# A change to a kernel

A Trainium2 kernel in raw Bass. Each change is traced through the code before it is run; then its result is given, and at the end why.

## The inputs

From the reference program:

~~~python
kernel_name = 'mk_prb_d1_jaxref_r8_603534'
_drawn_inputs = setup_inputs
def setup_inputs(seed: int=0):
    np.random.seed(seed)
    _w = jnp.asarray
    def _L0_attn_setup():
        import jax, jax.numpy as jnp
        import numpy as np
        N_HEAD = 16
        MIN_CTX = 32
        FULL_CTX = 128
        def _pruning_ratio(T):
            if T < MIN_CTX:
                return 1.0
            if T >= FULL_CTX:
                return 0.2
            progress = (T - MIN_CTX) / (FULL_CTX - MIN_CTX)
            return 0.5 - 0.3 * progress
        key = jax.random.key(seed)
        ks = jax.random.split(key, 3)
        B, T, C = (2, 256, 128)
        x = jax.random.normal(ks[0], (B, T, C), jnp.float32)
        w_attn = jax.random.normal(ks[1], (3 * C, C), jnp.float32) * 0.02
        b_attn = jnp.zeros((3 * C,), jnp.float32)
        w_proj = jax.random.normal(ks[2], (C, C), jnp.float32) * 0.02
        b_proj = jnp.zeros((C,), jnp.float32)
        return {'x': x, 'w_attn': w_attn, 'b_attn': b_attn, 'w_proj': w_proj, 'b_proj': b_proj}
    _L0_attn_in = _L0_attn_setup()
    def _L0_ffn_setup():
        import jax, jax.numpy as jnp
        import numpy as np
        B, S, D_MODEL, D_FF, E, R, TOP_K = (4, 256, 128, 512, 8, 16, 2)
        key = jax.random.key(seed)
        ks = jax.random.split(key, 9)
        sd = 1.0 / np.sqrt(D_MODEL)
        return {'hidden_states': jax.random.normal(ks[0], (B, S, D_MODEL), jnp.float32), 'wi': jax.random.normal(ks[1], (D_FF, D_MODEL), jnp.float32) * sd, 'bi': jax.random.normal(ks[2], (D_FF,), jnp.float32) * 0.01, 'wo': jax.random.normal(ks[3], (D_MODEL, D_FF), jnp.float32) * (1.0 / np.sqrt(D_FF)), 'bo': jax.random.normal(ks[4], (D_MODEL,), jnp.float32) * 0.01, 'lora_A': jax.random.normal(ks[5], (E, R, D_MODEL), jnp.float32) * sd, 'lora_B': jax.random.normal(ks[6], (E, D_FF, R), jnp.float32) * 0.02, 'gate_w': jax.random.normal(ks[7], (E, D_MODEL), jnp.float32) * sd, 'gate_b': jax.random.normal(ks[8], (E,), jnp.float32) * 0.01}
    _L0_ffn_in = _L0_ffn_setup()
    _d = {'L0_attn_x': _L0_attn_in['x'], 'L0_attn_w_attn': _L0_attn_in['w_attn'], 'L0_attn_b_attn': _L0_attn_in['b_attn'], 'L0_attn_w_proj': _L0_attn_in['w_proj'], 'L0_attn_b_proj': _L0_attn_in['b_proj'], 'L0_ffn_wi': _L0_ffn_in['wi'], 'L0_ffn_bi': _L0_ffn_in['bi'], 'L0_ffn_wo': _L0_ffn_in['wo'], 'L0_ffn_bo': _L0_ffn_in['bo'], 'L0_ffn_lora_A': _L0_ffn_in['lora_A'], 'L0_ffn_lora_B': _L0_ffn_in['lora_B'], 'L0_ffn_gate_w': _L0_ffn_in['gate_w'], 'L0_ffn_gate_b': _L0_ffn_in['gate_b']}
    _x0 = _d['L0_attn_x']
    _d['L0_attn_x'] = jax.random.normal(jax.random.fold_in(jax.random.key(seed), 1), (8, 512, 128), dtype=_x0.dtype)
    del _x0
    return _d
def setup_inputs(seed=0):
    import zlib
    import numpy as np
    out = dict(_drawn_inputs(seed))
    spreads = {'L0_attn_b_attn': (0.0, 0.531), 'L0_attn_b_proj': (0.0, 0.1)}
    factors = {'L0_attn_w_attn': 8.0,
     'L0_attn_w_proj': 3.586,
     'L0_ffn_bi': 8.0,
     'L0_ffn_bo': 6.371,
     'L0_ffn_gate_b': 23.412}
    for name, (base, spread) in spreads.items():
        noise = np.random.default_rng([zlib.crc32(name.encode()), seed]).standard_normal(out[name].shape)
        drawn = base * np.exp(spread * noise) if base else spread * noise
        out[name] = jnp.asarray(drawn.astype(out[name].dtype))
    for name, factor in factors.items():
        out[name] = (out[name] * factor).astype(out[name].dtype)
    return out
~~~

## The kernel

This version passes the check below. Parts that the changes do not touch are left out, as marked.

~~~python
from contextlib import ExitStack
import concourse.bass as bass
from concourse import mybir
F32 = mybir.dt.float32
BF16 = mybir.dt.bfloat16
ALU = mybir.AluOpType
ACT = mybir.ActivationFunctionType
# ... lines 8 to 13 stand in the diff
NF = FF // P
KEEP = max(1, int(T * 0.2)) - 1
SCALE = 1.0 / HD ** 0.5
EPS = 1e-5
BIG = 1.0e30
MARK = -3.0e38
FAST = 2
SLACK = 8 * FAST
HALVINGS = 8
REACH = 1.25
AIM = KEEP - SLACK / 2 + 0.5
PADS = SLACK
ROUNDS = -(-KEEP // 8)
WIDE = PADS + T
VW = HD + 1
# ... lines 29 to 31 left out
ROWS = 96
UNITS = [(a, h, 4 // w) for a, w in ((0, 1), (1, 2), (2, 4), (3, 4)) for h in range(0, NH, 4 // w)]
NU = len(UNITS)
LAST = [max(u for u in range(NU) if UNITS[u][0] == a) for a in range(NA)]
HEADS_TO = [sum(x[2] for x in UNITS[:u + 1]) for u in range(NU)]
OFF = [P * a * (a + 1) // 2 for a in range(NA + 1)]
FOFF = [sum(T - P * x for x in range(c)) for c in range(NA + 1)]
NS_RING, NT_RING, NM_RING = 3, 2, 2
# ... lines 40 to 55 stand in the diff
        jobs = [(-1, (name, 0), "act") for name in SETUP_JOBS] if setup else []
# ... lines 57 to 63 stand in the diff
        for i, (t, key, who) in enumerate(jobs):
            self.at.setdefault(t, []).append(key)
# ... lines 66 to 74 left out
def build(nc, x, w_attn, b_attn, w_proj, b_proj, wi, bi, wo, bo, lora_a, lora_b, gate_w, gate_b, out):
    ctx = ExitStack()
    with ctx:
# ... lines 78 to 82 left out
        ident16 = sb("ident16", [P, P], BF16)
        ones = sb("ones", [P, T])
        later = sb("later", [P, 2, T])
        causal = sb("causal", [P, P])
        minus_half = sb("minus_half", [P, NA])
# ... lines 88 to 107 left out
        wi_t = sb("wi_t", [C, FF])
        wo_t = sb("wo_t", [P, NF, C])
        b_t = sb("b_t", [NE * R, FF])
        a_t = sb("a_t", [C, NE * R])
# ... lines 112 to 116 left out
        xs = sb("xs", [P, 2, NA, C])
        stats = sb("stats", [P, NA, 6])
        mv = sb("mv", [P, NA, 2])
        var = sb("var", [P, NA])
        rstd = sb("rstd", [P, NA])
        xn = sb("xn", [P, NA, C])
        xnt = sb("xnt", [C, 2, T])
        qk32 = sb("qk32", [P, 2, T])
        parts = sb("parts", [P, 2, 3, T], BF16)
        qs = sb("qs", [ROWS, 2, NH, T], BF16)
        ks = sb("ks", [ROWS, 2, NH, T], BF16)
        va = sb("va", [P, 2, NA, NH * VW])
        s0 = sb("s0", [P, FOFF[NA]])
        ft = sb("ft", [P, FOFF[NA]])
        nf = sb("nf", [P, OFF[NA]])
        work = sb("work", [P, NA, WIDE])
        junk = sb("junk", [P, 2, T], BF16)
        greatest = sb("greatest", [P, NA])
        halves = sb("halves", [P, HALVINGS, NA])
        cut = sb("cut", [P, NA])
        above = sb("above", [P, NA])
# ... lines 138 to 140 left out
        flag = sb("flag", [1, 1])
# ... lines 142 to 148 left out
        top8 = sb("top8", [P, NA, 8])
        mask = sb("mask", [P, 2, OFF[NA]])
        logit = sb("logit", [P, NA, NE])
        less = sb("less", [P, NA, NE + 1])
        expd = sb("expd", [P, NA, NE + 1])
        eq = sb("eq", [P, NA, NE])
        tie = sb("tie", [P, NA, NE])
        hot = sb("hot", [P, 2, NA, NE])
        best = sb("best", [P, 4, NA])
        den = sb("den", [P, NA])
        vsum = sb("vsum", [P, 2, NA])
        rest = sb("rest", [P, 2, T])
        hot_x = sb("hot_x", [P, 2, 2, NA, NE * R], BF16)
# ... lines 162 to 165 left out
        down = sb("down", [P, NA, C])
# ... lines 167 to 174 left out
        ps_s = [bank(f"ps_s{i}") for i in range(NS_RING)]
# ... lines 176 to 184 left out
        w_in, x_in, const, w_prep = s["w_in"], s["x_in"], s["const"], s["w_prep"]
        scored, masked, shifted, turned = s["scored"], s["masked"], s["shifted"], s["turned"]
        weighed, summed, normed = s["weighed"], s["summed"], s["normed"]
        m_full, act_read, dve_read = s["m_full"], s["act_read"], s["dve_read"]
        varred, rooted, xn_done, split, stacked = s["varred"], s["rooted"], s["xn_done"], s["split"], s["stacked"]
        less_done, exp_done, hot_done, hot_wide = s["less_done"], s["exp_done"], s["hot_done"], s["hot_wide"]
        scanned, nf_done, selected, mask_done = s["scanned"], s["nf_done"], s["selected"], s["mask_done"]
        h_sum, stored = s["h_sum"], s["stored"]
        dve_chain, pool_chain, act_chain, sel = s["dve_chain"], s["pool_chain"], s["act_chain"], s["sel"]
        zeroed, halved, counted, rested, parted = s["zeroed"], s["halved"], s["counted"], s["rested"], s["parted"]
        again = s["again"]
        x_d = x.rearrange("b (a p) c -> b p a c", p=P)
# ... lines 197 to 204 stand in the diff
                eng.wait_ge(m_full, full(name, k))
            def wait_read(eng, name, k):
                who, n = plan.reads[name, k]
                eng.wait_ge(act_read if who == "act" else dve_read, n)
            def m_bank(name, k):
                return ps_m[plan.place[name, k] % NM_RING]
            with nc.Block() as block:
# ... lines 212 to 218 stand in the diff
                def _(sp):
                    if setup:
                        sp.dma_start(xs[:, 0, :, :], x_d[0]).then_inc(x_in, 16)
                        sp.dma_start(raw_attn, w_attn.rearrange("(t p) c -> p t c", p=P)).then_inc(w_in, 16)
                        sp.dma_start(raw_wi, wi.rearrange("(f p) c -> p f c", p=P)).then_inc(w_in, 16)
                        sp.dma_start(raw_wo, wo).then_inc(w_in, 16)
# ... lines 225 to 227 left out
                        sp.dma_start(raw_a, lora_a.rearrange("e r c -> (e r) c")).then_inc(w_in, 16)
                        sp.dma_start(raw_wp, w_proj).then_inc(w_in, 16)
                        sp.dma_start(raw_gate[:, :], gate_w).then_inc(w_in, 16)
                        sp.dma_start(raw_bi[:, :], bi.rearrange("(f p) -> f p", p=P)).then_inc(w_in, 16)
                        sp.dma_start(raw_bqk[:, :], b_attn[0:2 * P].rearrange("(t p) -> t p", p=P)).then_inc(w_in, 16)
                        sp.dma_start(bias_row[:, 0:P], b_attn[2 * P:3 * P].rearrange("(o p) -> o p", o=1))\
                            .then_inc(w_in, 16)
# ... lines 235 to 250 stand in the diff
                                sp.wait_ge(split, 2 * k + t + 1)
                                stack, part = ((qs, Q_PART), (ks, K_PART))[t]
                                for j in range(len(part)):
                                    sp.dma_start(stack[8 * j:8 * j + 8, into(k), :, :], parts[:, t, part[j], :])\
# ... lines 255 to 260 stand in the diff
                        store(sp, steps - 1, 1)
                        sp.wait_ge(stored, 32 * steps)
                    sp.wait_ge(stacked, 192 * preps)
                @block.gpsimd
                def _(pool):
                    chain = [0]
                    def link(ins):
                        chain[0] += 1
                        ins.then_inc(pool_chain, 1)
                        pool.wait_ge(pool_chain, chain[0])
                    if setup:
# ... lines 272 to 279 left out
                        for j in range(2):
                            link(nc.gpsimd.affine_select(out=later[:, j, :], in_=later[:, j, :], compare_op=ALU.is_gt,
                                                         fill=0.0, base=0, pattern=[[1, T]], channel_multiplier=-1))
                        link(nc.gpsimd.affine_select(out=later[:, 0, :], in_=later[:, 0, :], compare_op=ALU.is_gt,
                                                     fill=0.0, base=0, pattern=[[0, T]], channel_multiplier=1))
                        link(nc.gpsimd.memset(causal[:, :], 0.0))
                        link(nc.gpsimd.affine_select(out=causal[:, :], in_=causal[:, :], compare_op=ALU.is_ge,
                                                     fill=-BIG, base=0, pattern=[[-1, P]], channel_multiplier=1))
                        link(nc.gpsimd.iota(query[:, :], pattern=[[P, NA]], base=1, channel_multiplier=1,
                                            allow_small_or_imprecise_dtypes=True))
# ... lines 290 to 295 stand in the diff
                            a, h0, g = UNITS[o]
                            w = P * (a + 1)
                            for j in range(g):
                                col = ar[:, t % NA_RING, w * j:w * j + w]
# ... lines 300 to 336 stand in the diff
                                    wait_read(pool, f"h{f}1", k)
                                    if f == 0 and k >= 1:
                                        wait_full(pool, "down", k - 1)
                                    nc.gpsimd.tensor_tensor(hsum[:, f, :], h[:, 2 * (f % 2), :], h[:, 2 * (f % 2) + 1, :],
                                                            ALU.add).then_inc(h_sum, 1)
                @block.scalar
                def _(act):
                    chain = [0]
                    def link(ins):
                        chain[0] += 1
                        ins.then_inc(act_chain, 1)
# ... lines 348 to 350 left out
                    if setup:
# ... lines 352 to 370 left out
                        copy(bqk_col[:, 0:1], m[:, 268:269], "small", 0, False, scale=SCALE)
# ... lines 372 to 377 stand in the diff
                            if plan.reads[name, n][0] != "act":
# ... lines 379 to 412 left out
                        if 0 <= u < NU * steps:
                            a, h0, g = UNITS[u % NU]
                            act.wait_ge(turned, u + 1)
                            if u >= NP_RING:
                                act.wait_ge(summed, u - NP_RING + 1)
# ... lines 418 to 446 stand in the diff
                        i_place = plan.place[name, n]
                        if i_place >= NM_RING:
                            wait_read(pe, *plan.last[i_place - NM_RING])
# ... lines 450 to 498 left out
                        elif name == "flag":
                            pe.wait_ge(sel, n + 1)
                            last = nc.tensor.matmul(m[0:1, 0:NA], ones[:, 0:1], bad[:, 0, :], start=True, stop=True)
                        elif name[0] == "f":
                            a = int(name[1])
                            pe.wait_ge(scanned, NA * (n + 1))
                            for j in range(a + 1):
# ... lines 506 to 522 stand in the diff
                                                    skip_group_check=(j == 1))
                        elif name == "down":
# ... lines 525 to 543 left out
                        last.then_inc(m_full, 1)
                    def score(u):
                        k, o = divmod(u, NU)
                        a, h0, g = UNITS[o]
                        w = P * (a + 1)
                        if o == 0 and k >= 1:
                            pe.wait_ge(stacked, 192 * k)
                        if u >= NS_RING:
# ... lines 552 to 559 stand in the diff
                        a, h0, g = UNITS[o]
                        pe.wait_ge(shifted, NH * NA * k + HEADS_TO[o])
                        if u >= NT_RING:
                            pe.wait_ge(weighed, u - NT_RING + 1)
                        for j in range(g * (a + 1)):
                            last = nc.tensor.transpose(ps_t[u % NT_RING][:, P * j:P * j + P],
                                                       ar[:, u % NA_RING, P * j:P * j + P], ident[:, :])
                        last.then_inc(turned, 1)
                    def weigh(u):
                        k, o = divmod(u, NU)
                        a, h0, g = UNITS[o]
                        pe.wait_ge(weighed, u + 1)
                        if h0 == 0 and NA * k + a >= 1:
                            pe.wait_ge(normed, NA * k + a)
                        for j in range(g):
                            hh = h0 + j
# ... lines 576 to 582 stand in the diff
                            fill(name, 0)
                    for t in range(end):
                        for name, n in plan.at.get(t, []):
                            fill(name, n)
# ... lines 587 to 593 left out
                def _(dve):
                    chain = [0]
                    def link(ins):
                        chain[0] += 1
                        ins.then_inc(dve_chain, 1)
                        dve.wait_ge(dve_chain, chain[0])
# ... lines 600 to 621 left out
                    def moments(n):
                        c = into(n)
                        dve.wait_ge(x_in, 16 * (n + 1))
                        for a in range(NA):
                            last = nc.vector.bn_stats(stats[:, a, :], xs[:, c, a, :])
                            last.then_inc(dve_chain, 1)
                            chain[0] += 1
                        dve.wait_ge(dve_chain, chain[0])
                        for a in range(NA):
                            nc.vector.bn_aggr(mv[:, a, :], stats[:, a, :]).then_inc(dve_chain, 1)
                            chain[0] += 1
                        dve.wait_ge(dve_chain, chain[0])
                        nc.vector.tensor_scalar(var[:, :], mv[:, :, 1], EPS, None, ALU.add).then_inc(varred, 1)
                    def normalise(n):
                        dve.wait_ge(rooted, n + 1)
                        if n >= 1:
                            wait_full(dve, "xt", n - 1)
                        for a in range(NA):
                            nc.vector.tensor_scalar(xn[:, a, :], xs[:, into(n), a, :], mv[:, a, 0:1], rstd[:, a:a + 1],
                                                    ALU.subtract, ALU.mult).then_inc(xn_done, 1)
# ... lines 642 to 670 left out
                    def share(n):
                        dve.wait_ge(exp_done, n + 1)
                        link(nc.vector.tensor_reduce(den[:, :], expd[:, :, 0:NE], AX, ALU.add))
                        link(nc.vector.reciprocal(den[:, :], den[:, :]))
                        c = into(n)
                        link(nc.vector.tensor_scalar(vsum[:, c, :], expd[:, :, NE:NE + 1].rearrange("p a o -> p (a o)"),
                                                     1.0, None, ALU.add))
                        link(nc.vector.tensor_tensor(vsum[:, c, :], vsum[:, c, :], den[:, :], ALU.mult))
# ... lines 679 to 694 left out
                    def search_start(n):
                        dve.wait_ge(dve_read, plan.reads[f"f{NA - 1}", n][1])
                        link(nc.vector.tensor_tensor(step_to[:, :], greatest[:, :], reach[:, :], ALU.mult))
                        for r in range(HALVINGS):
                            link(nc.vector.tensor_scalar(halves[:, r, :], step_to[:, :], 0.5 ** (r + 1), None, ALU.mult))
                        nc.vector.tensor_copy(cut[:, :], halves[:, 0, :]).then_inc(halved, 1)
                    def search_count(n, r):
# ... lines 702 to 706 left out
                        for a in (0, 1):
                            w = P * (a + 1)
                            chain[0] += 1
                            nc.vector.tensor_scalar(work[:, a, PADS:PADS + w], nf[:, OFF[a]:OFF[a + 1]], cut[:, a:a + 1],
                                                    None, ALU.is_lt, ALU.add, accum_out=above[:, a:a + 1])\
                                .then_inc(dve_chain, 1)
                    def search_step(n, r):
                        dve.wait_ge(dve_chain, chain[0])
                        dve.wait_ge(counted, 2 * HALVINGS * n + 2 * (r + 1))
                        link(nc.vector.tensor_tensor(step_to[:, :], above[:, :], few[:, :], ALU.is_ge))
# ... lines 717 to 723 stand in the diff
                        for a in range(NA):
                            chain[0] += 1
# ... lines 726 to 731 stand in the diff
                                                            in1=count[:, :], op0=ALU.mult, op1=ALU.add))
                        link(nc.vector.tensor_scalar(bad[:, 1, :], bad[:, 1, :], KEEP - SLACK - 0.5, None, ALU.is_lt))
                        nc.vector.tensor_tensor(bad[:, 0, :], bad[:, 0, :], bad[:, 1, :], ALU.add).then_inc(sel, 1)
                        link(nc.vector.tensor_scalar(count[:, :], count[:, :], SLACK - KEEP, None, ALU.add))
                        link(nc.vector.tensor_tensor(pads01[:, :, :], pad_no[:, :, :],
# ... lines 737 to 759 stand in the diff
                        dve.wait_ge(dve_read, plan.reads["flag", n][1])
                        link(nc.vector.tensor_copy(flag_i[:, :], flag[:, :]))
                        failed = dve.value_load(flag_i[0:1, 0:1])
                        with dve.If(failed > 0):
                            dve.sem_clear(again)
                            nc.vector.memset(work[:, :, 0:PADS], MARK).then_inc(again, 1)
                            dve.wait_ge(again, 1)
                            nc.vector.memset(work[:, :, 0:8 * ROUNDS - KEEP], 1.0e37).then_inc(again, 1)
# ... lines 768 to 780 left out
                    def penalties():
                        for a in range(NA):
                            data = work[:, a, PADS:PADS + P * (a + 1)]
                            nc.vector.tensor_scalar(data, data, MARK / 2, -BIG, ALU.is_gt, ALU.mult).then_inc(selected, 1)
                    for t in range(end):
                        k, o = divmod(t, NU)
                        for name, n in plan.at.get(t, []):
# ... lines 788 to 790 left out
                            if name == "v":
# ... lines 792 to 795 left out
                                elif n >= 1:
                                    dve.wait_ge(summed, NU * n)
# ... lines 798 to 803 left out
                            elif name == "gate":
                                route(n)
                            elif name[0] == "s":
# ... lines 807 to 813 stand in the diff
                                if n >= 1 and a == 0:
                                    dve.wait_ge(mask_done, NA * n)
                                nc.vector.tensor_scalar(nf[:, OFF[a]:OFF[a + 1]], m[:, 0:P * (a + 1)], -1.0, None,
                                                        ALU.mult, ALU.min, accum_out=greatest[:, a:a + 1])\
                                    .then_inc(dve_read, 1)
                            elif name[0:4] == "mask":
# ... lines 820 to 824 left out
                                nc.vector.tensor_tensor(zm[:, j, :], m[:, :], z[:, :], ALU.mult).then_inc(dve_read, 1)
                            elif name == "down":
# ... lines 827 to 834 stand in the diff
                                wait_full(dve, name, n)
                                wait_read(dve, "down", n)
# ... lines 837 to 842 left out
                        if k < steps:
                            a, h0, g = UNITS[o]
# ... lines 845 to 848 left out
                            if h0 == 0 and k >= 1:
                                dve.wait_ge(mask_done, NA * (k - 1) + a + 1)
# ... lines 851 to 857 stand in the diff
                                if t == NU * kk + LAST[a] + LAG_P:
                                    dve.wait_ge(summed, NU * kk + LAST[a] + 1)
                                    if kk >= 1:
                                        wait_full(dve, f"yt{a}", kk - 1)
                                    o3 = ps_o[:, 0:NH * VW].rearrange("p (h d) -> p h d", d=VW)
                                    link(nc.vector.reciprocal(rec[:, :].rearrange("p (h o) -> p h o", o=1),
                                                              o3[:, :, HD:VW]))
                                    nc.vector.tensor_tensor(
# ... lines 866 to 897 stand in the diff
    import numpy as _np
# ... lines 899 to 911 left out
~~~

## The check

Each version is built for the chip and then run in the instruction-level simulator with its race detector on. The run must end, and the outputs must be finite and agree with the reference within bounds. A version can fail by a data race, a semaphore race, a deadlock, NaN or inf, wrong values, a read of memory that it has not written, or a refusal by the build. The simulator fills memory that was never written with NaN and refuses most reads of bytes that still belong to an earlier tile.

## Change 1, to the kernel above

~~~diff
--- before.py
+++ after.py
@@ -8,6 +8,7 @@
 AX = mybir.AxisListType.X
 P = 128
 B, T, C = 8, 512, 128
+STEPS = 4
 NH, HD = 16, 8
 NA = T // P
 FF, NE, R = 512, 8, 16
@@ -40,16 +41,22 @@
 NA_RING, NP_RING = 6, 4
 LAG_T, LAG_P = 3, 6
 TAIL = 12
-HIDDEN_AT = (12, 19, 25, 31)
-FFN_JOBS = [("z", 1, "act"), ("mask0", 5, "dve"), ("mask1", 9, "dve")] + \
+HIDDEN_AT = (14, 18, 22, 26)
+FFN_JOBS = [("z", 1, "act"), ("mask0", 2, "dve"), ("mask1", 3, "dve")] + \
     [(f"h{f}{j}", HIDDEN_AT[f] + j, "act") for f in range(NF) for j in range(2)] + \
-    [("down", 37, "dve")]
+    [("down", 31, "dve")]
 ATT_JOBS = [(f"yt{a}", LAST[a] + LAG_P + 2, "act") for a in range(NA)] + \
     [("proj0", 39, "dve"), ("proj1", LAST[3] + LAG_P + 4, "dve")]
-PREP_JOBS = [("xt", 2, "act"), ("q", 3, "act"), ("k", 4, "act"), ("v", 7, "dve"), ("gate", 8, "dve")] + \
-    [(f"s{c}", 11 + c, "dve") for c in range(NA)] + [(f"f{a}", 15 + a, "dve") for a in range(NA)] + \
-    [("flag", 38, "dve")]
-SEARCH_AT = 20
+EARLY_JOBS = [("xt", 2, "act"), ("q", 3, "act"), ("k", 4, "act"), ("gate", 8, "dve")]
+LATE_JOBS = [(f"s{c}", c, "dve") for c in range(NA)] + [("v", 4, "dve")] + \
+    [(f"f{a}", 5 + a, "dve") for a in range(NA)] + [("flag", 31, "dve")]
+AHEAD = 10
+SEARCH_AT = 9
+MARK_AT = SEARCH_AT + 2 * HALVINGS
+def early_at(n):
+    return NU * n - AHEAD if n else 0
+def late_at(n):
+    return NU * n + 5 if n else 11
 SETUP_JOBS = ["w_attn", "w_in", "w_out", "lora_b", "small", "rows"]
 class Plan:
     def __init__(self, steps, preps, setup):
@@ -57,7 +64,8 @@
         for k in range(steps):
             jobs += [(NU * k + o, (name, k), who) for name, o, who in FFN_JOBS + ATT_JOBS]
         for n in range(preps):
-            jobs += [(NU * n + o, (name, n), who) for name, o, who in PREP_JOBS]
+            jobs += [(early_at(n) + o, (name, n), who) for name, o, who in EARLY_JOBS]
+            jobs += [(late_at(n) + o, (name, n), who) for name, o, who in LATE_JOBS]
         jobs.sort(key=lambda x: x[0])
         self.at, self.number, self.place, self.reads, self.last = {}, {}, {}, {}, []
         counts = {"act": 0, "dve": 0}
@@ -197,8 +205,12 @@
         out_d = out.rearrange("b (a p) c -> b p a c", p=P)
         def run_block(i, steps, preps, setup=False):
             plan = Plan(steps, preps, setup)
-            into = (lambda n: 0) if setup else (lambda n: 1 - n)
-            end = NU * max(steps, preps) + (TAIL if steps else 0)
+            into = (lambda n: 0) if setup else (lambda n: (n + 1) % 2)
+            end = NU * max(steps, preps) + TAIL
+            def early(t):
+                return [(n, t - early_at(n)) for n in range(preps) if t >= early_at(n)]
+            def late(t):
+                return [(n, t - late_at(n)) for n in range(preps) if t >= late_at(n)]
             def full(name, k):
                 return plan.number[name, k] + 1
             def wait_full(eng, name, k):
@@ -212,7 +224,7 @@
                 def store(sp, k, part):
                     wait_read(sp, ("proj0", "proj1")[part], k)
                     lo, hi = ((0, NA - 1), (NA - 1, NA))[part]
-                    b = i * 2 + k
+                    b = i * STEPS + k
                     sp.dma_start(out_d[bass.ds(b, 1), :, lo:hi, :].rearrange("o p a c -> p (o a) c"),
                                  res[:, lo:hi, :]).then_inc(stored, 16)
                 @block.sync
@@ -235,16 +247,20 @@
                         sp.dma_start(bias_row[:, P:P + NE], gate_b.rearrange("(o p) -> o p", o=1)).then_inc(w_in, 16)
                         sp.dma_start(bp_row[:, :], b_proj.rearrange("(o p) -> o p", o=1)).then_inc(w_in, 16)
                         sp.dma_start(bo_row[:, :], bo.rearrange("(o p) -> o p", o=1)).then_inc(w_in, 16)
+                    def fetch(n):
+                        if n >= 1:
+                            wait_read(sp, "down", n - 1)
+                        b = i * STEPS + (1 + n)
+                        if n == STEPS - 1:
+                            b = (B - STEPS) - i * (B - STEPS)
+                        sp.dma_start(xs[:, into(n), :, :],
+                                     x_d[bass.ds(b, 1)].rearrange("o p a c -> p (o a) c")).then_inc(x_in, 16)
+                    if not setup:
+                        fetch(0)
                     for k in range(max(steps, preps)):
                         if k < preps:
-                            if not setup:
-                                if k >= 1:
-                                    wait_read(sp, "down", k - 1)
-                                b = i * 2 + (1 + k)
-                                sp.dma_start(xs[:, into(k), :, :],
-                                             x_d[bass.ds(b, 1)].rearrange("o p a c -> p (o a) c")).then_inc(x_in, 16)
                             for t in range(2):
-                                if t == 0 and k >= 1 and not setup:
+                                if t == 0 and k >= 1:
                                     sp.wait_ge(scored, NU * k)
                                 if setup:
                                     sp.wait_ge(zeroed, 2)
@@ -255,6 +271,8 @@
                                         .then_inc(stacked, 16)
                         if k >= 1 and steps:
                             store(sp, k - 1, 1)
+                        if not setup and k + 1 < preps:
+                            fetch(k + 1)
                         if k < steps:
                             store(sp, k, 0)
                     if steps:
@@ -290,6 +308,39 @@
                         link(nc.gpsimd.iota(pad_no[:, :, :], pattern=[[0, NA], [1, PADS]], base=0, channel_multiplier=0,
                                             allow_small_or_imprecise_dtypes=True))
                         nc.gpsimd.memset(va[:, :, :, :], 1.0).then_inc(const, 1)
+                    def pool_early(n, e):
+                        if e == 0:
+                            pool.wait_ge(varred, n + 1)
+                            if setup:
+                                pool.wait_ge(pool_chain, chain[0])
+                            nc.gpsimd.tensor_tensor(rstd[:, :], var[:, :], minus_half[:, :], ALU.pow).then_inc(rooted, 1)
+                        if e in (4, 5):
+                            j = e - 4
+                            wait_read(pool, ("q", "k")[j], n)
+                            nc.gpsimd.tensor_tensor(rest[:, j, :], qk32[:, j, :], parts[:, j, 0, :], ALU.subtract)\
+                                .then_inc(rested, 1)
+                        if e in (6, 7):
+                            j = e - 6
+                            pool.wait_ge(parted, 2 * n + j + 1)
+                            nc.gpsimd.tensor_tensor(parts[:, j, 2, :], rest[:, j, :], parts[:, j, 1, :], ALU.subtract)\
+                                .then_inc(split, 1)
+                    def pool_late(n, e):
+                        if 5 <= e < 5 + NA:
+                            a = e - 5
+                            wait_read(pool, f"f{a}", n)
+                            edge = nf[:, OFF[a] + P * a:OFF[a + 1]]
+                            nc.gpsimd.tensor_tensor(edge, edge, causal[:, :], ALU.add).then_inc(nf_done, 1)
+                        if MARK_AT + 7 <= e < MARK_AT + 7 + NA:
+                            a = e - MARK_AT - 7
+                            pool.wait_ge(selected, NA * n + a + 1)
+                            edge = work[:, a, PADS + P * a:PADS + P * a + P]
+                            link(nc.gpsimd.affine_select(out=edge, in_=edge, compare_op=ALU.not_equal, fill=0.0,
+                                                         base=0, pattern=[[-1, P]], channel_multiplier=1))
+                            if not setup:
+                                pool.wait_ge(masked, NH * NA * n)
+                            nc.gpsimd.tensor_tensor(mask[:, into(n), OFF[a]:OFF[a + 1]], nf[:, OFF[a]:OFF[a + 1]],
+                                                    work[:, a, PADS:PADS + P * (a + 1)], ALU.add)\
+                                .then_inc(mask_done, 1)
                     for t in range(end):
                         k, o = divmod(t, NU)
                         if k < steps:
@@ -300,37 +351,10 @@
                                 pool.wait_ge(masked, NH * NA * k + HEADS_TO[o] - g + j + 1)
                                 nc.gpsimd.tensor_scalar(col, col, -1.0, mx[:, t % NA_RING, j:j + 1], ALU.mult, ALU.add)\
                                     .then_inc(shifted, 1)
-                        if k < preps and o == 0:
-                            pool.wait_ge(varred, k + 1)
-                            if setup:
-                                pool.wait_ge(pool_chain, chain[0])
-                            nc.gpsimd.tensor_tensor(rstd[:, :], var[:, :], minus_half[:, :], ALU.pow).then_inc(rooted, 1)
-                        if k < preps and o in (4, 5):
-                            j = o - 4
-                            wait_read(pool, ("q", "k")[j], k)
-                            nc.gpsimd.tensor_tensor(rest[:, j, :], qk32[:, j, :], parts[:, j, 0, :], ALU.subtract)\
-                                .then_inc(rested, 1)
-                        if k < preps and o in (6, 7):
-                            j = o - 6
-                            pool.wait_ge(parted, 2 * k + j + 1)
-                            nc.gpsimd.tensor_tensor(parts[:, j, 2, :], rest[:, j, :], parts[:, j, 1, :], ALU.subtract)\
-                                .then_inc(split, 1)
-                        if k < preps and 15 <= o < 15 + NA:
-                            a = o - 15
-                            wait_read(pool, f"f{a}", k)
-                            edge = nf[:, OFF[a] + P * a:OFF[a + 1]]
-                            nc.gpsimd.tensor_tensor(edge, edge, causal[:, :], ALU.add).then_inc(nf_done, 1)
-                        if k < preps and o == 40:
-                            for a in range(NA):
-                                pool.wait_ge(selected, NA * k + a + 1)
-                                edge = work[:, a, PADS + P * a:PADS + P * a + P]
-                                link(nc.gpsimd.affine_select(out=edge, in_=edge, compare_op=ALU.not_equal, fill=0.0,
-                                                             base=0, pattern=[[-1, P]], channel_multiplier=1))
-                                if not setup:
-                                    pool.wait_ge(masked, NH * NA * k)
-                                nc.gpsimd.tensor_tensor(mask[:, into(k), OFF[a]:OFF[a + 1]], nf[:, OFF[a]:OFF[a + 1]],
-                                                        work[:, a, PADS:PADS + P * (a + 1)], ALU.add)\
-                                    .then_inc(mask_done, 1)
+                        for n, e in early(t):
+                            pool_early(n, e)
+                        for n, e in late(t):
+                            pool_late(n, e)
                         if k < steps:
                             for f in range(NF):
                                 if o == dict((n, q) for n, q, _ in FFN_JOBS)[f"h{f}1"] + 1:
@@ -372,6 +396,31 @@
                         copy(bqk_col[:, 1:2], m[:, 269:270], "small", 0)
                         wait_full(act, "rows", 0)
                         copy(bias_b[:, :], m_bank("rows", 0)[:, 0:P + NE], "rows", 0)
+                    def act_early(n, e):
+                        if e == 9:
+                            act.wait_ge(less_done, n + 1)
+                            nc.scalar.activation(expd[:, :, :], less[:, :, :], ACT.Exp).then_inc(exp_done, 1)
+                            if n >= 1:
+                                wait_full(act, "mask1", n - 1)
+                            for j in range(2):
+                                nc.scalar.activation(
+                                    hot_x[:, into(n), j].rearrange("p a (e r) -> p (a e) r", r=R),
+                                    hot[:, j].rearrange("p a (e o) -> p (a e) o", o=1).to_broadcast([P, NA * NE, R]),
+                                    ACT.Identity).then_inc(hot_wide, 1)
+                        if e in (5, 6):
+                            j = e - 5
+                            act.wait_ge(rested, 2 * n + j + 1)
+                            nc.scalar.activation(parts[:, j, 1, :], rest[:, j, :], ACT.Identity).then_inc(parted, 1)
+                    def act_late(n, e):
+                        if SEARCH_AT <= e < MARK_AT and (e - SEARCH_AT) % 2 == 0:
+                            r = (e - SEARCH_AT) // 2
+                            act.wait_ge(halved, (HALVINGS + 1) * n + r + 1)
+                            if r == 0:
+                                act.wait_ge(nf_done, NA * (n + 1))
+                            for a in (2, 3):
+                                nc.scalar.activation(junk[:, a - 2, 0:P * (a + 1)], nf[:, OFF[a]:OFF[a + 1]], ACT.Sign,
+                                                     bias=cut[:, a:a + 1], scale=-1.0, accum_out=above[:, a:a + 1])\
+                                    .then_inc(counted, 1)
                     for t in range(end):
                         k, o = divmod(t, NU)
                         for name, n in plan.at.get(t, []):
@@ -418,29 +467,10 @@
                             w = P * (a + 1) * g
                             nc.scalar.activation(pr[:, u % NP_RING, 0:w], ps_t[u % NT_RING][:, 0:w], ACT.Exp, scale=-1.0)\
                                 .then_inc(weighed, 1)
-                        if k < preps and o == 9:
-                            act.wait_ge(less_done, k + 1)
-                            nc.scalar.activation(expd[:, :, :], less[:, :, :], ACT.Exp).then_inc(exp_done, 1)
-                            if k >= 1 and not setup:
-                                wait_full(act, "mask1", k - 1)
-                            for j in range(2):
-                                nc.scalar.activation(
-                                    hot_x[:, into(k), j].rearrange("p a (e r) -> p (a e) r", r=R),
-                                    hot[:, j].rearrange("p a (e o) -> p (a e) o", o=1).to_broadcast([P, NA * NE, R]),
-                                    ACT.Identity).then_inc(hot_wide, 1)
-                        if k < preps and o in (5, 6):
-                            j = o - 5
-                            act.wait_ge(rested, 2 * k + j + 1)
-                            nc.scalar.activation(parts[:, j, 1, :], rest[:, j, :], ACT.Identity).then_inc(parted, 1)
-                        if k < preps and SEARCH_AT <= o < SEARCH_AT + 2 * HALVINGS and (o - SEARCH_AT) % 2 == 0:
-                            r = (o - SEARCH_AT) // 2
-                            act.wait_ge(halved, (HALVINGS + 1) * k + r + 1)
-                            if r == 0:
-                                act.wait_ge(nf_done, NA * (k + 1))
-                            for a in (2, 3):
-                                nc.scalar.activation(junk[:, a - 2, 0:P * (a + 1)], nf[:, OFF[a]:OFF[a + 1]], ACT.Sign,
-                                                     bias=cut[:, a:a + 1], scale=-1.0, accum_out=above[:, a:a + 1])\
-                                    .then_inc(counted, 1)
+                        for n, e in early(t):
+                            act_early(n, e)
+                        for n, e in late(t):
+                            act_late(n, e)
                 @block.tensor
                 def _(pe):
                     def fill(name, n):
@@ -506,17 +536,17 @@
                                 at = FOFF[j] + P * (a - j)
                                 last = nc.tensor.transpose(m[:, P * j:P * j + P], ft[:, at:at + P], ident[:, :])
                         elif name == "z":
-                            last = nc.tensor.matmul(m[:, :], a_t[:, :], xnt[:, n, :], start=True, stop=True)
+                            last = nc.tensor.matmul(m[:, :], a_t[:, :], xnt[:, n % 2, :], start=True, stop=True)
                         elif name[0:4] == "mask":
                             j = int(name[4])
                             for a in range(NA):
-                                last = nc.tensor.matmul(m[:, P * a:P * a + P], hot_x[:, n, j, a, :], ident16[:, :],
+                                last = nc.tensor.matmul(m[:, P * a:P * a + P], hot_x[:, n % 2, j, a, :], ident16[:, :],
                                                         start=True, stop=True)
                         elif name[0] == "h":
                             f, j = int(name[1]), int(name[2])
                             wait_read(pe, f"mask{j}", n)
                             if j == 0:
-                                nc.tensor.matmul(m[:, :], wi_t[:, P * f:P * f + P], xnt[:, n, :], start=True, stop=False)
+                                nc.tensor.matmul(m[:, :], wi_t[:, P * f:P * f + P], xnt[:, n % 2, :], start=True, stop=False)
                             else:
                                 wait_read(pe, f"h{f}0", n)
                             last = nc.tensor.matmul(m[:, :], b_t[:, P * f:P * f + P], zm[:, j, :], start=False, stop=True,
@@ -552,8 +582,8 @@
                             kk, oo = divmod(u - NS_RING, NU)
                             pe.wait_ge(masked, NH * NA * kk + HEADS_TO[oo])
                         for j in range(g):
-                            last = nc.tensor.matmul(ps_s[u % NS_RING][:, w * j:w * j + w], qs[:, k, h0 + j, P * a:P * a + P],
-                                                    ks[:, k, h0 + j, 0:w], start=True, stop=True)
+                            last = nc.tensor.matmul(ps_s[u % NS_RING][:, w * j:w * j + w], qs[:, k % 2, h0 + j, P * a:P * a + P],
+                                                    ks[:, k % 2, h0 + j, 0:w], start=True, stop=True)
                         last.then_inc(scored, 1)
                     def turn(u):
                         k, o = divmod(u, NU)
@@ -576,7 +606,7 @@
                             for c in range(a + 1):
                                 at = P * ((a + 1) * j + c)
                                 last = nc.tensor.matmul(ps_o[:, VW * hh:VW * hh + VW], pr[:, u % NP_RING, at:at + P],
-                                                        va[:, k, c, VW * hh:VW * hh + VW], start=(c == 0), stop=(c == a))
+                                                        va[:, k % 2, c, VW * hh:VW * hh + VW], start=(c == 0), stop=(c == a))
                         last.then_inc(summed, 1)
                     if setup:
                         for name in SETUP_JOBS:
@@ -717,7 +747,7 @@
                         link(nc.vector.scalar_tensor_tensor(out=step_to[:, :], in0=step_to[:, :], scalar=-0.5,
                                                             in1=halves[:, r, :], op0=ALU.add, op1=ALU.mult))
                         nc.vector.tensor_tensor(cut[:, :], cut[:, :], step_to[:, :], ALU.add).then_inc(halved, 1)
-                    def search_end(n):
+                    def under_threshold(n):
                         dve.wait_ge(halved, (HALVINGS + 1) * (n + 1))
                         link(nc.vector.scalar_tensor_tensor(out=cut[:, :], in0=all_low[:, :], scalar=-BIG / 10,
                                                             in1=cut[:, :], op0=ALU.mult, op1=ALU.add))
@@ -726,6 +756,7 @@
                             nc.vector.tensor_scalar(work[:, a, PADS:PADS + P * (a + 1)], nf[:, OFF[a]:OFF[a + 1]],
                                                     cut[:, a:a + 1], None, ALU.is_ge, ALU.add,
                                                     accum_out=count[:, a:a + 1]).then_inc(dve_chain, 1)
+                    def in_reach():
                         dve.wait_ge(dve_chain, chain[0])
                         link(nc.vector.tensor_scalar(bad[:, 0, :], count[:, :], KEEP + 0.5, None, ALU.is_gt))
                         link(nc.vector.scalar_tensor_tensor(out=bad[:, 1, :], in0=all_low[:, :], scalar=1000.0,
@@ -737,23 +768,23 @@
                                                      count[:, :].rearrange("p (a o) -> p a o", o=1)
                                                      .to_broadcast([P, NA, PADS]), ALU.is_lt))
                         link(nc.vector.tensor_scalar(work[:, :, 0:PADS], pads01[:, :, :], 3.1e38, MARK, ALU.mult, ALU.add))
+                    def marks():
                         for a in range(NA):
                             chain[0] += 1
                             data = work[:, a, PADS:PADS + P * (a + 1)]
                             nc.vector.scalar_tensor_tensor(out=data, in0=data, scalar=MARK, in1=nf[:, OFF[a]:OFF[a + 1]],
                                                            op0=ALU.mult, op1=ALU.add).then_inc(dve_chain, 1)
                         dve.wait_ge(dve_chain, chain[0])
-                    def rounds():
-                        for _ in range(FAST):
-                            for a in range(NA):
-                                chain[0] += 1
-                                nc.vector.max(top8[:, a, :], work[:, a, 0:PADS + P * (a + 1)]).then_inc(dve_chain, 1)
-                            for a in range(NA):
-                                dve.wait_ge(dve_chain, chain[0] - (NA - 1) + a)
-                                row = work[:, a, 0:PADS + P * (a + 1)]
-                                nc.vector.match_replace(row, top8[:, a, :], row, MARK).then_inc(dve_chain, 1)
-                            chain[0] += NA
-                            dve.wait_ge(dve_chain, chain[0])
+                    def one_round():
+                        for a in range(NA):
+                            chain[0] += 1
+                            nc.vector.max(top8[:, a, :], work[:, a, 0:PADS + P * (a + 1)]).then_inc(dve_chain, 1)
+                        for a in range(NA):
+                            dve.wait_ge(dve_chain, chain[0] - (NA - 1) + a)
+                            row = work[:, a, 0:PADS + P * (a + 1)]
+                            nc.vector.match_replace(row, top8[:, a, :], row, MARK).then_inc(dve_chain, 1)
+                        chain[0] += NA
+                        dve.wait_ge(dve_chain, chain[0])
                     def rounds_from_scratch(n):
                         wait_full(dve, "flag", n)
                         nc.vector.tensor_reduce(flag[:, :], m_bank("flag", n)[0:1, 0:NA], AX, ALU.add).then_inc(dve_read, 1)
@@ -807,7 +838,6 @@
                                 forget(n, int(name[1]))
                             elif name == "flag":
                                 rounds_from_scratch(n)
-                                penalties()
                             elif name[0] == "f":
                                 a = int(name[1])
                                 wait_full(dve, name, n)
@@ -827,8 +857,8 @@
                                 wait_full(dve, name, n)
                                 for a in range(NA):
                                     ins = nc.vector.scalar_tensor_tensor(
-                                        out=down[:, a, :], in0=m[:, P * a:P * a + P], scalar=vsum[:, n, a:a + 1],
-                                        in1=xs[:, n, a, :], op0=ALU.mult, op1=ALU.add)
+                                        out=down[:, a, :], in0=m[:, P * a:P * a + P], scalar=vsum[:, n % 2, a:a + 1],
+                                        in1=xs[:, n % 2, a, :], op0=ALU.mult, op1=ALU.add)
                                 ins.then_inc(dve_read, 1)
                             elif name[0:4] == "proj":
                                 lo, hi = ((0, NA - 1), (NA - 1, NA))[int(name[4])]
@@ -851,7 +881,7 @@
                             for j in range(g):
                                 nc.vector.tensor_tensor_reduce(
                                     out=ar[:, t % NA_RING, w * j:w * j + w], in0=ps_s[t % NS_RING][:, w * j:w * j + w],
-                                    in1=mask[:, k, OFF[a]:OFF[a + 1]], scale=1.0, scalar=MARK, op0=ALU.add, op1=ALU.max,
+                                    in1=mask[:, k % 2, OFF[a]:OFF[a + 1]], scale=1.0, scalar=MARK, op0=ALU.add, op1=ALU.max,
                                     accum_out=mx[:, t % NA_RING, j:j + 1]).then_inc(masked, 1)
                         for kk in range(steps):
                             for a in range(NA):
@@ -866,32 +896,38 @@
                                         y[:, a, :, :], o3[:, :, 0:HD],
                                         rec[:, :].rearrange("p (h o) -> p h o", o=1).to_broadcast([P, NH, HD]), ALU.mult)\
                                         .then_inc(normed, 1)
-                        if k < preps:
-                            if o == 0:
-                                moments(k)
+                        for n, e in early(t):
+                            if e == 0:
+                                moments(n)
                                 if setup:
                                     constants()
-                            if o == 1:
-                                normalise(k)
-                            if o == 10:
-                                share(k)
-                            if o == SEARCH_AT - 1:
-                                search_start(k)
-                            if SEARCH_AT <= o < SEARCH_AT + 2 * HALVINGS:
-                                (search_step if (o - SEARCH_AT) % 2 else search_count)(k, (o - SEARCH_AT) // 2)
-                            if o == SEARCH_AT + 2 * HALVINGS:
-                                search_end(k)
-                            if o == SEARCH_AT + 2 * HALVINGS + 1:
-                                rounds()
+                            if e == 1:
+                                normalise(n)
+                            if e == 10:
+                                share(n)
+                        for n, e in late(t):
+                            if e == SEARCH_AT - 1:
+                                search_start(n)
+                            if SEARCH_AT <= e < MARK_AT:
+                                (search_step if (e - SEARCH_AT) % 2 else search_count)(n, (e - SEARCH_AT) // 2)
+                            if e == MARK_AT:
+                                under_threshold(n)
+                            if e == MARK_AT + 1:
+                                in_reach()
+                            if e == MARK_AT + 2:
+                                marks()
+                            if MARK_AT + 3 <= e < MARK_AT + 3 + FAST:
+                                one_round()
+                            if e == 32:
+                                penalties()
             with nc.Block() as clear:
                 @clear.sync
                 def _(sp):
                     for one in s.values():
                         sp.sem_clear(one)
         run_block(0, 0, 1, setup=True)
-        with nc.Fori(0, B // 2 - 1) as i:
-            run_block(i, 2, 2)
-        run_block(B // 2 - 1, 2, 1)
+        with nc.Fori(0, B // STEPS) as i:
+            run_block(i, STEPS, STEPS)
 _INS = ['L0_attn_x', 'L0_attn_w_attn', 'L0_attn_b_attn', 'L0_attn_w_proj', 'L0_attn_b_proj', 'L0_ffn_wi', 'L0_ffn_bi',
         'L0_ffn_wo', 'L0_ffn_bo', 'L0_ffn_lora_A', 'L0_ffn_lora_B', 'L0_ffn_gate_w', 'L0_ffn_gate_b']
 def kernel(**inputs):
~~~

### Trace

1. Hunks in order.
- Constants: `STEPS = 4`, job tables split into `EARLY_JOBS` and `LATE_JOBS`, `SEARCH_AT = 9`, `MARK_AT = 25`, `early_at`, `late_at`.
- Plan: places of the `ps_m` ring.
- run_block: `into` becomes `(n + 1) % 2`, `end` always has TAIL.
- SP: `fetch`, `x_in`, `xs`, batch index, output index `i * STEPS + k`.
- Pool: `pool_early`, `pool_late`, with mask building one block per trip.
- Act: `act_early`, `act_late`.
- PE: slots of `xnt`, `hot_x`, `qs`, `ks`, `va` indexed modulo 2.
- DVE: `search_end` and `rounds` cut up, `penalties` moved, slots of `vsum`, `xs`, `mask` modulo 2.
- Driver: `Fori(0, 2)` with four steps and four preps.

2. Numbers. UNITS has 4 + 8 + 16 + 16 = 44 entries, so NU = 44 and LAST = [3, 11, 27, 43]. Early starts: 0, 34, 78, 122. Late starts: 11, 49, 93, 137. `end` is 188 in the loop and 56 in setup. The last late action is e = 35, at t = 172 in the loop and t = 46 in setup. The last job is proj1 of step 3, at 132 + 53 = 185. All lie below `end`.

3. Batches. Prep n fetches `i*4 + 1 + n`. For n = 3, `b = (B - STEPS) - i * (B - STEPS)` gives 4 at i = 0 and 0 at i = 1. Both are in range, and the second feeds nothing. Prep 3 lands in slot 0, where step 0 of the next trip reads. Prep 0 lands in slot 1 for step 1. Outputs are 0..3 and 4..7, so every batch is stored once. The build must accept an integer minus a loop expression, which is not shown but ordinary.

4. Does `fetch` overwrite `xs` too soon? Fetch n writes slot (n+1)%2, last read by down of step n-1. `wait_read(sp, "down", n - 1)` closes it. Down n-1 is at offset 31, and `moments(n)` waits `x_in` at offset 34. In SP's iteration n-1 the fetch stands after the stacks of prep n-1 and after `store(n-2, 1)`, whose proj1 is at offset 9. No cycle appears. Fetch n follows a DVE instruction later than the previous `x_in` wait, so only one fetch is in flight on that semaphore.

5. `xnt`: xt of prep n is copied at offset 36 of step n-1 into the slot that z and h of step n-1 read. Those matmuls are at 1 to 27. The skill page on TensorE says matmuls complete in program order, and Act waits for xt's `m_full`, so the reads have ended. V of prep n reads the slot at 44n + 9, before xt of n+2.

6. `qs` and `ks`: stacks of prep n write the slot that step n-1 scores from. `sp.wait_ge(scored, NU * k)` closes it, and PE reaches score(44n-1) without those DMAs. `score(44n)` waits `stacked >= 192n`, which prep n-1 provides. Could prep n's increments meet that wait? They can now arrive around it, since split n comes at 44n-4 and 44n-3. They could substitute for missing ones only if prep n-1's DMAs were unfinished when prep n rewrites `parts`. The `parts` guard is in left-out lines (q copy or s fill). Either form drains prep n-1 first, as s of prep n-1 is at least 26 trips earlier. Nothing printed shows a fault, though this closes less firmly than the rest.

7. `va`: V of prep n is at 44n + 9 and waits `summed >= 44n`. `weigh(44n-1)` is issued at 44n + 5, after `normed` for the block before, so the wait can end. Had V stayed in the early list at 44n-3, DVE would have waited for its own later `normed`. Moving it to late avoids that.

8. `hot_x` and `vsum`: Act writes `hot_x` at 44n-1, after `wait_full(act, "mask1", n - 1)`, whose job is at 44(n-1) + 3. `share(n)` at 44n writes the `vsum` slot that down n-1 read on the same DVE queue at offset 31. Its read was signalled and SP waited for it before the fetch whose `x_in` DVE then awaited. Ordered.

9. Search. f3 is at e = 8, and `search_start` runs later in the same trip. Act counts at e = 9, 11, ..., 23, DVE steps at 10, ..., 24. `halved` reaches 9 per prep, matching `(HALVINGS + 1) * (n + 1)`. `under_threshold` is e = 25, `in_reach` 26, `marks` 27, rounds 28 and 29, flag job 31, penalties 32. PE's flag waits `sel`, given at 26. At each cut in `search_end` and `rounds`, the piece before ends in a link or a wait on `chain[0]`, or the piece after begins with such a wait, so work interposed between them only raises the count.

10. Mask, the tight place: prep 0 has penalties at t = 43 and pool masks at 43, 44, 45, 46. DVE at t = 44 waits `mask_done >= 1`. Pool at t = 43 first shifts unit 43, whose `masked` precedes penalties on DVE, then waits `selected`, then builds mask 0. DVE can proceed, and Pool's shift of unit 44 comes after. Mask 1 is built at 44 and wanted at 48, mask 2 at 45 and wanted at 56, mask 3 at 46 and wanted at 72. Later preps have 37 to 40 of the preceding step. Overwrite of `mask` is held by `masked >= 64n`. `nf` and `work` of prep n are held by `mask_done >= 4n` at f0: for n = 1 that is t = 54 against 46.

11. PSUM ring of two. The printed h1 has `start=False` and waits for h0's read, so the pair shares a bank. Two other jobs between them would block. Step 0: h00 (14), s3 (14), h01 (15): one. h10 (18), f2 (18), h11 (19), then yt1 and f3: one, because step jobs are appended before prep jobs and the sort is stable. Steady steps: f3 is at 13 and yt1 sorts after h11, so none. At t = 42 the order is flag 0, then gate 1, on all engines alike. At 44k + 36 it is flag k, then xt k+1. Yt3 (51) follows `normed` at 49, proj1 (53) follows it, and both keep order with s2 and v.

12. Setup. V moved after the s jobs, so its wait on `const`, if any, no longer precedes them. `normalise` waits `rooted`, and Pool issues that power after `pool.wait_ge(pool_chain, chain[0])`, so the linked constants exist. In setup only V has to be ordered after the `va` memset.

13. `res`, `down`, `hsum`: down is at 31, after proj1 of the previous step at 9. Hidden sums are at 16, 20, 24, 28, before 31. Final `stored` is 32 * 4 = 128, two stores per step. Consistent.

14. Weighing. No certain fault was found. Residual risks are slot indices or waits in left-out lines and the `stacked` wait of step 6. The riskiest new access is Pool's mask build for step 1 at t = 43 to 46, closed by `dve.wait_ge(mask_done, NA * (k - 1) + a + 1)`. The forecast is a pass.

Verdict before the run: it passes the check (chance of passing: 80 in 100).

### Result

The version passed the check.

## Why change 1 passed

A near version read memory that it had not written, or went out of bounds:

~~~text
RuntimeError: Attempt to read data for sbuf tensor mask (id: 67) accessed memory that's uninitialized
~~~

From that version to this one:

~~~diff
--- before.py
+++ after.py
@@ -207,5 +207,5 @@
             plan = Plan(steps, preps, setup)
             into = (lambda n: 0) if setup else (lambda n: (n + 1) % 2)
-            end = NU * max(steps, preps) + (TAIL if steps else 0)
+            end = NU * max(steps, preps) + TAIL
             def early(t):
                 return [(n, t - early_at(n)) for n in range(preps) if t >= early_at(n)]
~~~

The easiest place to break is the setup run, whose masks feed step 0 of the first trip. There `steps` is 0, `preps` is 1 and `late_at(0)` is 11. `MARK_AT` is 9 + 16 = 25, so `MARK_AT + 7 <= e < MARK_AT + 7 + NA` covers e = 32 to 35: Pool builds query blocks 0 to 3 of slot 0 at t = 43, 44, 45 and 46. The old Pool code built all four in one trip at offset 40.

`end = NU * max(steps, preps) + TAIL` gives 44 + 12 = 56, so `range(end)` reaches all four. The near version's `(TAIL if steps else 0)` gives 44; its last trip is 43, and only block 0 is written. In the loop, step 0 reads `mask[:, k % 2, OFF[a]:OFF[a + 1]]` at slot 0. The wait on `mask_done` stands under `if h0 == 0 and k >= 1`, so step 0 has no wait that would expose the gap as a hang. The first missing block is a = 1, needed from unit 4. The message names `mask` as uninitialized; that this block is the one met is likely, since no block is printed.

The rule comes from the code: every trip on which a stage acts must be below `end`. The message shows the cost. Inside the loop, `end` is 188 and the last mask build is at 172.

The trace in hindsight. Step 2 decided it: e = 35 falls at t = 46 in setup, below 56. Recounted, this is right, and it is the margin that the near version loses. Step 14 ranked another access highest, the step 1 masks with their `mask_done` wait; that wait does not guard the setup masks. One reason in step 7 is false. `weigh(44n-1)` needs only the `normed` of block a = 2, which DVE gives at 44n-11, before 44n-3. A V job at 44n-3 would have waited for sums that need DVE's own later `masked` of units up to 44n-1. Its conclusion, that moving V to the late list avoids a deadlock, stands. Step 6 rested partly on a left-out guard of `parts`, and step 12 on an unseen wait on `const`. The pass settles both for this simulated run with its race detector; it settles nothing about the chip, which was not run.

To carry over. When a block of work is spread over later trips of a software pipeline, recount its last trip against the loop's end for every call, the setup call with no steps included, and check whether the consumer has any wait that would show the missing part.
